# A change to a kernel

A Trainium2 kernel in raw Bass. Each change is traced through the code before it is run; then its result is given, and at the end why.

## The inputs

From the reference program:

~~~python
kernel_name = 'mk_adj_ffn_d2_adj_r2_74f5d0'
~~~

The reference program's inputs, by name, type and shape:

~~~text
x: float32 [4096, 128]
adj: float32 [4096, 4096]
L0_gnn_W_proj: float32 [128, 128]
L0_gnn_b_proj: float32 [128]
L0_gnn_W_gcn: float32 [128, 128]
L0_gnn_b_gcn: float32 [128]
L0_ffn_Wr: float32 [128, 8]
L0_ffn_W1s: float32 [128, 512]
L0_ffn_b1s: float32 [512]
L0_ffn_W2s: float32 [512, 128]
L0_ffn_b2s: float32 [128]
L0_ffn_W1p: float32 [8, 128, 512]
L0_ffn_b1p: float32 [8, 512]
L0_ffn_W2p: float32 [8, 512, 128]
L0_ffn_b2p: float32 [8, 128]
L1_gnn_W: float32 [128, 128]
L1_gnn_b: float32 [128]
L1_gnn_a: float32 [8, 32]
L1_ffn_router_w: float32 [8, 128]
L1_ffn_w1: float32 [8, 341, 128]
L1_ffn_w2: float32 [8, 128, 341]
L1_ffn_w3: float32 [8, 341, 128]
~~~

## The kernel

This version passes the check below. Parts that the changes do not touch are left out, as marked.

~~~python
import concourse.bass as bass
from concourse import mybir
from contextlib import ExitStack
F32 = mybir.dt.float32
BF16 = mybir.dt.bfloat16
ALU = mybir.AluOpType
ACT = mybir.ActivationFunctionType
AX = mybir.AxisListType
P = 128
N = 4096
W = 512
CHUNKS = N // W
TILES = N // P
HEADS = 8
HD = 16
EPS = 1e-5
COLS = HD + 1
PART = 3 * COLS
# ... lines 19 to 27 left out
    def sbuf(self, name, shape, dt=F32):
        return self.stack.enter_context(self.nc.sbuf_tensor(f"{self.stage}_{name}", shape, dt))
    def psum(self, name, shape, dt=F32):
        return self.stack.enter_context(self.nc.psum_tensor(f"{self.stage}_{name}", shape, dt))
    def sem(self, name):
        return self.stack.enter_context(self.nc.semaphore(f"{self.stage}_{name}"))
# ... lines 34 to 42 left out
        x_in, const_ready, mean_ready, centred_ready, square_ready, var_ready = map(
            s.sem, ("x_in", "const_ready", "mean_ready", "centred_ready", "square_ready", "var_ready"))
# ... lines 45 to 101 left out
    UNIT = 4
    UNITS = TILES // UNIT
    RING = 4
    with Scope(nc, "graph") as s:
        xn = s.sbuf("xn", [P, N])
# ... lines 107 to 112 left out
        adj = s.sbuf("adj", [P, RING, UNIT, W])
        sim = s.sbuf("sim", [P, 2, UNIT, W])
        absent = s.sbuf("absent", [P, 2, UNIT, W], BF16)
# ... lines 116 to 122 left out
        adj_in = [s.sem(f"adj_in{r}") for r in range(RING)]
# ... lines 124 to 130 left out
        x_ready = s.sem("x_ready")
        stored, pool_turn = s.sem("stored"), s.sem("pool_turn")
# ... lines 133 to 245 left out
def route(nc, stage, xn_dram, w_router, identity_dram, gates_dram, guard):
    E = 8
    with Scope(nc, stage) as s:
        xn = s.sbuf("xn", [P, N])
# ... lines 250 to 254 left out
        top, total, best1, best2 = (s.sbuf(n, [P, TILES]) for n in ("top", "total", "best1", "best2"))
# ... lines 256 to 258 left out
        loaded, ranked, logits, shifted, powers, step, gates_mm, gates_ready, stored = map(
            s.sem, ("loaded", "ranked", "logits", "shifted", "powers", "step", "gates_mm", "gates_ready", "stored"))
        with nc.Block() as block:
# ... lines 262 to 269 left out
            def _(pe):
                pe.wait_ge(loaded, 48)
                for t in range(TILES):
                    last = nc.tensor.matmul(logit_ps[:, t, :], xn[:, t * P:(t + 1) * P], wr[:, :],
# ... lines 274 to 276 left out
                for c in range(CHUNKS):
                    if c >= 4:
                        pe.wait_ge(gates_ready, c - 3)
                    for t in range(4):
                        last = nc.tensor.transpose(gate_ps[:, c % 4, t * P:(t + 1) * P],
# ... lines 282 to 291 left out
            def _(dve):
                steps = 0
                def done(ins):
                    nonlocal steps
                    steps += 1
                    ins.then_inc(step, 1)
                    dve.wait_ge(step, steps)
# ... lines 299 to 329 left out
def experts(nc, stage, x_dram, xn_dram, gates_dram, w_up, w_down, bias_up, bias_down, shared, widths, x_out):
# ... lines 331 to 336 left out
    with Scope(nc, stage) as s:
# ... lines 338 to 342 left out
        xn = s.sbuf("xn", [P, 2, W])
        gates = s.sbuf("gates", [P, 2, 8, W])
        hid = s.sbuf("hid", [P, 2, BLOCKS, W])
        part = s.sbuf("part", [P, 2, W])
# ... lines 347 to 353 left out
        act_ready = s.sem("act_ready")
        hid_ready = s.sem("hid_ready")
        y_mm = s.sem("y_mm")
        y_taken = s.sem("y_taken")
        summed = s.sem("summed")
        stored = s.sem("stored")
        hidden_done = act_ready if shared else hid_ready
        with nc.Block() as block:
            @block.sync
            def _(sp):
                sp.dma_start(up[:, :, :, :], w_up).then_inc(loaded, 16)
                sp.dma_start(down[:, :, :, :], w_down).then_inc(loaded, 16)
                sp.dma_start(x[:, :], x_dram).then_inc(loaded, 16)
# ... lines 367 to 369 left out
                with sp.Fori(0, CHUNKS // 2) as c2:
                    for cc in range(2):
                        c = c2 * 2 + cc
                        sp.wait_ge(xn_used, c + 1)
                        sp.dma_start(xn[:, cc, :], xn_dram[:, bass.ds(c * W, W)]).then_inc(xn_in[cc], 16)
                        sp.wait_ge(summed, c * EXPERTS + 1)
                        sp.dma_start(gates[:, cc, :, :], gates_dram[:, bass.ds(c * W, W)].rearrange(
                            "(o e) n -> o e n", o=1).broadcast_to([P, 8, W])).then_inc(gates_in[cc], 16)
                sp.wait_ge(summed, CHUNKS * EXPERTS + EXPERTS + 1)
                sp.dma_start(x_out, x[:, :]).then_inc(stored, 16)
                sp.wait_ge(stored, 16)
            @block.tensor
            def _(pe):
                pe.wait_ge(loaded, 16 * (5 if shared else 3))
                def expert_down(c2, q):
                    e = q % EXPERTS
                    pe.wait_ge(y_taken, c2 * PER + (q + 1))
                    for b in range(BLOCKS):
                        pe.wait_ge(hidden_done, c2 * (PER * BLOCKS) + (q * BLOCKS + b + 1 + BLOCKS))
                        last = nc.tensor.matmul(y_ps[:, q % 2, :], down[0:widths[b], e, b, :],
                                                hid[0:widths[b], q % 2, b, :],
                                                start=b == 0, stop=b == BLOCKS - 1)
                    last.then_inc(y_mm, 1)
                with pe.Fori(0, CHUNKS // 2) as c2:
                    for q in range(PER):
# ... lines 395 to 397 left out
                        for b in range(BLOCKS):
# ... lines 399 to 402 left out
                            for i in range(UPS):
                                last = nc.tensor.matmul(up_ps[i][0:widths[b], b, :],
                                                        up[:, i, e, starts[b]:starts[b] + widths[b]],
                                                        xn[:, cc, :], start=True, stop=True)
                            last.then_inc(up_mm, 1)
                        if e == EXPERTS - 1:
                            pe.wait_ge(up_mm, c2 * (PER * BLOCKS) + (q + 1) * BLOCKS)
                            pe.sem_inc(xn_used, 1)
# ... lines 411 to 414 left out
            def _(act):
                act.sem_inc(act_ready, BLOCKS)
                act.wait_ge(loaded, 16 * (5 if shared else 3))
                with act.Fori(0, CHUNKS // 2) as c2:
                    for q in range(PER):
                        e = q % EXPERTS
                        act.wait_ge(y_mm, c2 * PER + (q + 1))
                        for b in range(BLOCKS):
                            act.wait_ge(up_mm, c2 * (PER * BLOCKS) + (q * BLOCKS + b + 1))
                            to, src = hid[0:widths[b], q % 2, b, :], up_ps[0][0:widths[b], b, :]
                            if shared:
                                nc.scalar.activation(to, src, ACT.Gelu,
                                                     bias=bup[0:widths[b], e, b:b + 1]).then_inc(act_ready, 1)
# ... lines 428 to 430 left out
            def _(dve):
                dve.sem_inc(xn_used, 2)
                dve.sem_inc(hid_ready, BLOCKS)
                dve.sem_inc(y_mm, 2)
                dve.sem_inc(y_taken, 2)
                dve.sem_inc(summed, EXPERTS + 1)
                dve.wait_ge(loaded, 16 * (5 if shared else 3))
                def gather_expert(c2, q):
# ... lines 439 to 444 left out
                    if shared and e == 0:
                        nc.vector.tensor_scalar(part[:, q % 2, :], y_ps[:, q % 2, :], bdown[:, 0:1], None,
                                                ALU.add).then_inc(y_taken, 1)
                    elif shared:
                        nc.vector.scalar_tensor_tensor(
                            out=part[:, q % 2, :], in0=y_ps[:, q % 2, :], scalar=bdown[:, e:e + 1],
                            in1=gates[:, cc, e - 1, :], op0=ALU.add, op1=ALU.mult).then_inc(y_taken, 1)
                    else:
                        nc.vector.tensor_tensor(part[:, q % 2, :], y_ps[:, q % 2, :], gates[:, cc, e, :],
                                                ALU.mult).then_inc(y_taken, 1)
                    dve.wait_ge(y_taken, n + 3)
                    dve.wait_ge(summed, n + (EXPERTS + 1))
                    nc.vector.tensor_tensor(xs, xs, part[:, q % 2, :], ALU.add).then_inc(summed, 1)
                with dve.Fori(0, CHUNKS // 2) as c2:
                    for q in range(PER):
                        if not shared:
                            for b in range(BLOCKS):
                                n = c2 * (PER * BLOCKS) + (q * BLOCKS + b + 1)
                                dve.wait_ge(act_ready, n + BLOCKS)
                                h = hid[0:widths[b], q % 2, b, :]
                                nc.vector.tensor_tensor(h, h, up_ps[1][0:widths[b], b, :],
                                                        ALU.mult).then_inc(hid_ready, 1)
                        if q:
                            gather_expert(c2, q - 1)
                    gather_expert(c2, PER - 1)
def attention(nc, x_dram, xn_dram, adj_dram, absent_dram, w_t, bias, a_parent, a_child,
              head_cols, head_blocks, bands, scales, identity_dram, x_out):
    UNIT = 2
    UNITS = TILES // UNIT
    GROUP = 4
    PAIR = 4 * PART
    RING = 3
    with Scope(nc, "attn") as s:
        vz = s.sbuf("vz", [P, TILES, HEADS // 2, PAIR], BF16)
        feats = s.sbuf("feats", [P, TILES, 3, P], BF16)
        gap = s.sbuf("gap", [P, TILES, HEADS])
        cmax = s.sbuf("cmax", [P, HEADS])
        cmax_col = s.sbuf("cmax_col", [P, 1])
        wt, parent_block = s.sbuf("wt", [P, P]), s.sbuf("parent_block", [P, P])
        parent_rep = s.sbuf("parent_rep", [P, HEADS, P])
        bcol, acol, pcol = s.sbuf("bcol", [P, 1]), s.sbuf("acol", [P, 1]), s.sbuf("pcol", [P, 1])
        heads8 = s.sbuf("heads8", [P, HEADS])
        blocks = s.sbuf("blocks", [P, P])
        with Scope(nc, "nodes") as t:
            xn = t.sbuf("xn", [P, N])
            nf_t = t.sbuf("nf_t", [P, N])
            nf = t.sbuf("nf", [P, TILES, P])
            ident = t.sbuf("ident", [P, P])
            child8 = t.sbuf("child8", [P, HEADS])
            child = t.sbuf("child", [P, TILES, HEADS])
            top8, picked = t.sbuf("top8", [P, HEADS]), t.sbuf("picked", [P, HEADS])
            w_v, w_z = t.sbuf("w_v", [P, TILES, HEADS]), t.sbuf("w_z", [P, TILES, HEADS])
            SLAB = 4
            full, rest = (t.sbuf(n, [P, SLAB, HEADS // 2, COLS]) for n in ("full", "rest"))
# ... lines 499 to 502 left out
            loaded, child_const, nf_mm, nf_ready, tr_mm, tr_ready, child_mm, step, reduced, exps = map(
                t.sem, ("loaded", "child_const", "nf_mm", "nf_ready", "tr_mm", "tr_ready", "child_mm", "step",
                        "reduced", "exps"))
            with nc.Block() as block:
# ... lines 507 to 512 left out
                def _(pe):
# ... lines 514 to 520 left out
                    for c in range(CHUNKS):
                        if c >= 4:
                            pe.wait_ge(tr_ready, c - 3)
                        for k in range(4):
                            j = c * 4 + k
                            last = nc.tensor.transpose(tr_ps[:, c % 4, k * P:(k + 1) * P],
                                                       nf_t[:, j * P:(j + 1) * P], ident[:, :])
                        last.then_inc(tr_mm, 1)
                    pe.wait_ge(child_const, 1)
                    for j in range(TILES):
                        last = nc.tensor.matmul(child_ps[:, j, :], nf_t[:, j * P:(j + 1) * P], child8[:, :],
                                                start=True, stop=True)
                    last.then_inc(child_mm, 1)
                @block.scalar
                def _(act):
                    act.wait_ge(loaded, 8 * 16)
                    for c in range(CHUNKS):
                        act.wait_ge(nf_mm, c + 1)
                        nc.scalar.activation(nf_t[:, c * W:(c + 1) * W], nf_ps[:, c % 2, :], ACT.Identity,
                                             bias=bcol[:, 0:1]).then_inc(nf_ready, 1)
                    act.wait_ge(step, 3)
                    nc.scalar.activation(w_v[:, :, :], gap[:, :, :], ACT.Exp, scale=-0.2).then_inc(exps, 1)
                    nc.scalar.activation(w_z[:, :, :], gap[:, :, :], ACT.Exp, scale=-1.0).then_inc(exps, 1)
                @block.gpsimd
                def _(pool):
                    pool.wait_ge(step, 2)
                    nc.gpsimd.partition_all_reduce(cmax[:, :], top8[:, :], P, bass.bass_isa.ReduceOp.max).then_inc(reduced, 1)
                @block.vector
                def _(dve):
                    steps = 0
                    def done(ins):
                        nonlocal steps
                        steps += 1
                        ins.then_inc(step, 1)
                        dve.wait_ge(step, steps)
                    dve.wait_ge(loaded, 8 * 16)
                    nc.vector.tensor_scalar(child8[:, :], heads8[:, :], acol[:, 0:1], None,
                                            ALU.mult).then_inc(child_const, 1)
# ... lines 559 to 584 left out
                    with dve.Fori(0, TILES // SLAB) as slab:
                        n = 0
                        def next_step(ins):
                            nonlocal n
                            n += 1
                            ins.then_inc(step, 1)
                            dve.wait_ge(step, slab * PER + (base + n))
                        rows = bass.ds(slab * SLAB, SLAB)
                        for weight, odd, at in ((w_v, 0, 0), (w_z, 0, PART), (w_z, 1, 2 * PART), (w_v, 1, 3 * PART)):
                            wh = weight[:, rows, odd::2]
                            fh = nf[:, rows, :].rearrange("p t (a b d) -> p t a b d", b=2, d=HD)[:, :, :, odd, :]
                            next_step(nc.vector.tensor_tensor(
                                full[:, :, :, 0:HD], fh, wh.rearrange("p t (a o) -> p t a o", o=1).broadcast_to(
                                    [P, SLAB, HEADS // 2, HD]), ALU.mult))
                            next_step(nc.vector.tensor_scalar(full[:, :, :, HD], wh, 1.0, None, ALU.mult))
                            for part in range(3):
                                to = vz[:, rows, :, at + part * COLS:at + (part + 1) * COLS]
                                next_step(nc.vector.tensor_scalar(to, (full if part == 0 else rest)[:, :, :, :], 1.0, None,
                                                                  ALU.mult))
# ... lines 604 to 609 stand in the diff
            nf_c = t.sbuf("nf_c", [P, W])
# ... lines 611 to 681 stand in the diff
                                                                holes[:, k % 2, j % UNIT, :],
                                                                start=first and part == 0, stop=final_ and part == 2)
                                    if j % UNIT == UNIT - 1:
                                        last.then_inc(holes_used, 1)
                                    pe.wait_ge(edges_ready, c * UNITS + (k + 3))
                                for pr in range(2):
# ... lines 688 to 694 stand in the diff
                                                            vz[:, j, 2 * g + i // 2, at:at + 2 * PART],
# ... lines 696 to 718 stand in the diff
                    with pool.Fori(0, CHUNKS) as c:
                        for k in range(UNITS):
                            pool.wait_ge(adj_in[k % 2], c * (UNITS // 2 * 16) + (k // 2 + 1) * 16)
                            pool.wait_ge(holes_used, c * UNITS + (k + 1))
                            pool.wait_ge(edges_ready, c * UNITS + (k + 1))
                            pool.sem_inc(pool_turn, 1)
                            nc.gpsimd.tensor_scalar(holes[:, k % 2, :, :], adj[:, k % 2, :, :], 0.0, None,
# ... lines 726 to 816 stand in the diff
    x1, x2, x3 = (scratch(f"x{i}", [P, N]) for i in (1, 2, 3))
    xn = [scratch(f"xn{i}", [P, N]) for i in range(4)]
    gates = [scratch(f"gates{i}", [8, N]) for i in range(2)]
    absent = scratch("absent", [1, N])
    layer_norm(nc, "norm0", a["x_t"], xn[0])
    filtered_graph(nc, a["x_t"], xn[0], a["adj"], a["w_proj"], a["b_proj"], a["w_gcn"], a["b_gcn"], x1, absent)
    layer_norm(nc, "norm1", x1, xn[1])
    route(nc, "route0", xn[1], a["w_router0"], a["identity"], gates[0], None)
    experts(nc, "ffn0", x1, xn[1], gates[0], a["up0"], a["down0"], a["bias_up0"], a["bias_down0"],
            True, [P] * 4, x2)
    layer_norm(nc, "norm2", x2, xn[2])
    attention(nc, x2, xn[2], a["adj"], absent, a["w_attn"], a["b_attn"], a["a_parent"], a["a_child"],
              a["head_cols"], a["head_blocks"], a["bands"], a["scales"], a["identity"], x3)
    layer_norm(nc, "norm3", x3, xn[3])
    route(nc, "route1", xn[3], a["w_router1"], a["identity"], gates[1], 1e-9)
    experts(nc, "ffn1", x3, xn[3], gates[1], a["up1"], a["down1"], None, None, False, [P, P, 85], out)
def kernel(**inputs):
    import numpy as np
    import concourse.bacc as bacc
# ... lines 836 to 839 left out
    for part in range(3):
        for blk in range(2):
            r = blk * PART + part * COLS
            for kind in range(3):
                sign = 1.0 if kind == 2 or (kind == 0) == (blk == 0) else -1.0
                at = P - HD + (HD if kind == 2 and blk == 1 else 0)
# ... lines 846 to 886 left out
~~~

## The check

Each version is built for the chip and then run in the instruction-level simulator with its race detector on. The run must end, and the outputs must be finite and agree with the reference within bounds. A version can fail by a data race, a semaphore race, a deadlock, NaN or inf, wrong values, a read of memory that it has not written, or a refusal by the build. The simulator fills memory that was never written with NaN and refuses most reads of bytes that still belong to an earlier tile.

## Change 1, to the kernel above

~~~diff
--- before.py
+++ after.py
@@ -604,6 +604,13 @@
                                 if part < 2:
                                     next_step(nc.vector.tensor_tensor(
                                         rest[:, :, :, :], (full if part == 0 else rest)[:, :, :, :], to, ALU.subtract))
+        EVENTS = 14
+        TAIL_NUM, TAIL_DEN, P_FEAT, U_LATE, NUM, DEN, FEATS, U_EARLY = 1, 2, 3, 4, 8, 9, 10, 11
+        RAW = 2
+        BY_ACT = (2, 3)
+        BIG = 2.0 ** 64
+        def event(c, e):
+            return c * EVENTS + (3 + e)
         with Scope(nc, "rows") as t:
             band = t.sbuf("band", [P, 6, SELW])
             xn, x, absent = t.sbuf("xn", [P, W]), t.sbuf("x", [P, W]), t.sbuf("absent", [P, W])
@@ -611,71 +618,122 @@
             adj = t.sbuf("adj", [P, 2, UNIT, W])
             holes = t.sbuf("holes", [P, 2, UNIT, W], BF16)
             edges = t.sbuf("edges", [P, TILES, W], BF16)
+            raw = t.sbuf("raw", [P, RAW, max(BY_ACT), W], BF16)
             picked = t.sbuf("picked", [P, RING, GROUP, W], BF16)
             u = t.sbuf("u", [P, HEADS, W])
             rho = t.sbuf("rho", [P, 2, W])
             scale_vz = t.sbuf("scale_vz", [P, 2])
+            big_gap = t.sbuf("big_gap", [P, TILES, HEADS])
             sums = t.sbuf("sums", [P, GROUP, W])
             zsums = t.sbuf("zsums", [P, 2, W])
-            total = t.sbuf("total", [P, 2, 2, W])
-            q_ps = t.psum("q_ps", [P, W])
+            hole_sum = t.sbuf("hole_sum", [P, W])
+            scales_i = t.sbuf("scales_i", [P, 2, W])
+            total = t.sbuf("total", [P, 2, W])
+            misc_ps = t.psum("misc_ps", [P, W])
             sel_ps = t.psum("sel_ps", [P, GROUP, W])
             hole_ps = t.psum("hole_ps", [P, W])
             pair_ps = t.psum("pair_ps", [P, 2, W])
-            high, low, gamma, eps = (sums[:, i, :] for i in range(GROUP))
-            const_in, chunk_in, x_in, stored = map(t.sem, ("const_in", "chunk_in", "x_in", "stored"))
+            const_in, chunk_in, x_in, big_ready, pool_turn = map(
+                t.sem, ("const_in", "chunk_in", "x_in", "big_ready", "pool_turn"))
             adj_in = [t.sem(f"adj_in{i}") for i in range(2)]
+            stored = t.sem("stored")
             holes_ready = t.sem("holes_ready")
             holes_used = t.sem("holes_used")
-            edges_ready, picked_ready, q_mm, q_taken = map(t.sem, ("edges_ready", "picked_ready", "q_mm", "q_taken"))
+            edges_ready = t.sem("edges_ready")
+            raw_ready = t.sem("raw_ready")
+            picked_ready = t.sem("picked_ready")
             step_mm = t.sem("step_mm")
+            misc_mm = t.sem("misc_mm")
+            misc_taken = t.sem("misc_taken")
             rho_ready = t.sem("rho_ready")
-            sums_ready, zsums_ready, tot_mm, tot_ready, final, x_ready = map(
-                t.sem, ("sums_ready", "zsums_ready", "tot_mm", "tot_ready", "final", "x_ready"))
-            exps_ready, pool_turn = t.sem("exps_ready"), t.sem("pool_turn")
-            QS = 2 + HEADS
-            FINAL = 10
+            sums_ready = t.sem("sums_ready")
+            zsums_ready = t.sem("zsums_ready")
+            bounds_ready, scales_ready = t.sem("bounds_ready"), t.sem("scales_ready")
+            final = t.sem("final")
+            x_ready = t.sem("x_ready")
+            FINAL = 7
+            def u_taken(c, g):
+                if g == 1:
+                    return event(c, NUM)
+                return event(c, TAIL_NUM) if not isinstance(c, int) else 1 + 5
+            def each_chunk(eng, run, after):
+                run(0, False)
+                with eng.Fori(1, CHUNKS) as c:
+                    run(c, True)
+                after(CHUNKS)
             with nc.Block() as block:
                 @block.sync
                 def _(sp):
+                    def load_adj(chunk, c, k):
+                        sp.wait_ge(holes_ready, c * UNITS + (k + 1))
+                        sp.dma_start(adj[:, k % 2, :, :], adj_dram[chunk, :, (k % UNITS) * UNIT:(k % UNITS + 1) * UNIT, :]
+                                     ).then_inc(adj_in[k % 2], 16)
+                    def load_last(c):
+                        cs = bass.ds((c - 1) * W, W)
+                        sp.wait_ge(stored, c * 16)
+                        sp.dma_start(x[:, :], x_dram[:, cs]).then_inc(x_in, 16)
+                        sp.wait_ge(x_in, c * 32 - 16)
+                        sp.dma_start(absent[:, :], absent_dram[:, cs].broadcast_to([P, W])).then_inc(x_in, 16)
+                    def store_last(c):
+                        sp.wait_ge(x_ready, c + 1)
+                        sp.dma_start(x_out[:, bass.ds((c - 1) * W, W)], x[:, :]).then_inc(stored, 16)
+                    def run(c, tail):
+                        following = (c + 1) % CHUNKS
+                        sp.wait_ge(misc_mm, event(c, -2))
+                        sp.dma_start(xn[:, :], xn_dram[:, bass.ds(following * W, W)]).then_inc(chunk_in, 16)
+                        for k in range(2, UNITS):
+                            load_adj(c, c, k)
+                            if k == 3 and tail:
+                                load_last(c)
+                        load_adj(following, c, UNITS)
+                        load_adj(following, c, UNITS + 1)
+                        if tail:
+                            store_last(c)
+                    def after(c):
+                        load_last(c)
+                        store_last(c)
+                        sp.wait_ge(stored, CHUNKS * 16 + 16)
+                        for i in range(2):
+                            sp.wait_ge(adj_in[i], (CHUNKS * UNITS // 2 + 1) * 16)
+                        sp.wait_ge(chunk_in, (CHUNKS + 1) * 16)
                     sp.dma_start(band[:, :, :], bands).then_inc(const_in, 16)
                     sp.dma_start(scale_vz[:, :], scales).then_inc(const_in, 16)
-                    with sp.Fori(0, CHUNKS) as c:
-                        cs = bass.ds(c * W, W)
-                        sp.wait_ge(x_ready, c + 1)
-                        sp.dma_start(xn[:, :], xn_dram[:, cs]).then_inc(chunk_in, 16)
-                        sp.wait_ge(stored, c * 16 + 16)
-                        sp.dma_start(x[:, :], x_dram[:, cs]).then_inc(x_in, 16)
-                        sp.wait_ge(x_in, c * 32 + 16)
-                        sp.dma_start(absent[:, :], absent_dram[:, cs].broadcast_to([P, W])).then_inc(x_in, 16)
-                        for k in range(UNITS):
-                            sp.wait_ge(holes_ready, c * UNITS + (k + 1))
-                            sp.dma_start(adj[:, k % 2, :, :],
-                                         adj_dram[c, :, k * UNIT:(k + 1) * UNIT, :]).then_inc(adj_in[k % 2], 16)
-                        sp.wait_ge(x_ready, c + 1 + 1)
-                        sp.dma_start(x_out[:, cs], x[:, :]).then_inc(stored, 16)
-                    sp.wait_ge(stored, CHUNKS * 16 + 16)
+                    sp.dma_start(xn[:, :], xn_dram[:, 0:W]).then_inc(chunk_in, 16)
+                    load_adj(0, 0, 0)
+                    load_adj(0, 0, 1)
+                    each_chunk(sp, run, after)
                 @block.tensor
                 def _(pe):
-                    pe.wait_ge(const_in, 32)
-                    with pe.Fori(0, CHUNKS) as c:
-                        pe.wait_ge(chunk_in, c * 16 + 16)
-                        pe.wait_ge(q_taken, c * QS + 1)
-                        nc.tensor.matmul(q_ps[:, :], wt[:, :], xn[:, :], start=True, stop=True).then_inc(q_mm, 1)
-                        for h in range(HEADS):
-                            pe.wait_ge(q_taken, c * QS + (h + 1) + 1)
-                            nc.tensor.matmul(q_ps[:, :], parent_rep[:, h, :], nf_c[:, :],
-                                             start=True, stop=True).then_inc(q_mm, 1)
+                    def through_misc(number, w, rhs):
+                        pe.wait_ge(misc_taken, number)
+                        nc.tensor.matmul(misc_ps[:, :], w, rhs, start=True, stop=True).then_inc(misc_mm, 1)
+                    def gather(c, e, g, nd, at):
+                        if at == 0:
+                            pe.wait_ge(misc_taken, event(c, e))
+                        for i in ((0, 1), (2, 3), (4, 5))[at]:
+                            if i < GROUP:
+                                off = (HEADS - 1 - (GROUP * g + i)) * HD
+                                w, rhs = band[0:2 * PART, 2 * (i % 2) + nd, off:off + P], sums[0:2 * PART, i, :]
+                            else:
+                                off = (HEADS - 1 - (GROUP * g + 2 * (i - GROUP))) * HD
+                                w, rhs = band[0:2 * PART, 4 + nd, off:off + P], zsums[0:2 * PART, i - GROUP, :]
+                            last = nc.tensor.matmul(misc_ps[:, :], w, rhs, start=i == 0, stop=i == 5)
+                        if at == 2:
+                            last.then_inc(misc_mm, 1)
+                    def gather_when_ready(c, n, e, g, at, nd):
+                        if at == 0 and nd == 0:
+                            pe.wait_ge(sums_ready, n * GROUP + (GROUP + 2))
+                            pe.wait_ge(zsums_ready, n + 2)
+                        gather(c, e, g, nd, at)
+                    def run(c, tail):
                         for g in range(2):
                             n = c * 2 + g
-                            if g == 0:
-                                pe.wait_ge(x_ready, c + 1)
-                            pe.wait_ge(tot_ready, n + 1)
-                            pe.wait_ge(sums_ready, n * GROUP + 1)
                             for j in range(TILES):
                                 first, final_ = j == 0, j == TILES - 1
+                                if first:
+                                    pe.wait_ge(zsums_ready, n + 1)
+                                k = j // UNIT
                                 if g == 0:
-                                    k = j // UNIT
                                     pe.wait_ge(holes_ready, c * UNITS + (k + 3))
                                     for part in range(3):
                                         last = nc.tensor.matmul(hole_ps[:, :], feats[:, j, part, :],
@@ -688,7 +746,9 @@
                                     nc.tensor.matmul(pair_ps[0:2 * PART, pr, :],
                                                      vz[:, j, 2 * g + pr, PART:3 * PART], edges[:, j, :],
                                                      start=first, stop=final_)
-                                pe.wait_ge(picked_ready, n * TILES + (j + 1) + 1)
+                                if first:
+                                    pe.wait_ge(sums_ready, n * GROUP + 2)
+                                pe.wait_ge(picked_ready, n * TILES + (j + 1 + RAW))
                                 for i in range(GROUP):
                                     at = (i % 2) * 2 * PART
                                     last = nc.tensor.matmul(sel_ps[0:2 * PART, i, :],
@@ -696,23 +756,32 @@
                                                             picked[:, j % RING, i, :],
                                                             start=first, stop=final_)
                                 last.then_inc(step_mm, 1)
-                            pe.wait_ge(zsums_ready, n + 1)
-                            pe.wait_ge(sums_ready, n * GROUP + GROUP + 1)
-                            for nd in range(2):
-                                for i in range(GROUP):
-                                    at = (HEADS - 1 - (GROUP * g + i)) * HD
-                                    nc.tensor.matmul(pair_ps[:, nd, :],
-                                                     band[0:2 * PART, 2 * (i % 2) + nd, at:at + P],
-                                                     sums[0:2 * PART, i, :], start=i == 0, stop=False)
-                                for pr in range(2):
-                                    at = (HEADS - 1 - (GROUP * g + 2 * pr)) * HD
-                                    last = nc.tensor.matmul(pair_ps[:, nd, :],
-                                                            band[0:2 * PART, 4 + nd, at:at + P],
-                                                            zsums[0:2 * PART, pr, :], start=False, stop=pr == 1)
-                                last.then_inc(tot_mm, 1)
-                        pe.wait_ge(q_taken, c * QS + (HEADS + 1) + 1)
-                        nc.tensor.matmul(q_ps[:, :], parent_block[:, :], nf_c[:, :],
-                                         start=True, stop=True).then_inc(q_mm, 1)
+                                if g == 1 or tail:
+                                    e = NUM if g == 1 else TAIL_NUM
+                                    if j in (3, 4, 5):
+                                        gather_when_ready(c, n - 1, e, 1 - g, j - 3, 0)
+                                    if j in (8, 9, 10):
+                                        gather_when_ready(c, n - 1, e + 1, 1 - g, j - 8, 1)
+                                if j == 13:
+                                    if g == 0:
+                                        through_misc(event(c, P_FEAT), parent_block[:, :], nf_c[:, :])
+                                    else:
+                                        pe.wait_ge(chunk_in, c * 16 + 32)
+                                        through_misc(event(c, FEATS), wt[:, :], xn[:, :])
+                                if j in (16, 19, 22, 25):
+                                    i = (j - 16) // 3
+                                    through_misc(event(c, (U_LATE, U_EARLY)[g] + i),
+                                                 parent_rep[:, GROUP * (1 - g) + i, :], nf_c[:, :])
+                    def after(c):
+                        for nd in range(2):
+                            for at in range(3):
+                                gather_when_ready(c, c * 2 - 1, TAIL_NUM + nd, 1, at, nd)
+                    pe.wait_ge(const_in, 32)
+                    pe.wait_ge(chunk_in, 16)
+                    through_misc(1, wt[:, :], xn[:, :])
+                    for i in range(GROUP):
+                        through_misc(2 + i, parent_rep[:, i, :], nf_c[:, :])
+                    each_chunk(pe, run, after)
                 @block.gpsimd
                 def _(pool):
                     pool.sem_inc(holes_ready, 2)
@@ -726,91 +795,165 @@
                                                     ALU.is_equal).then_inc(holes_ready, 1)
                 @block.scalar
                 def _(act):
-                    act.sem_inc(edges_ready, 2)
-                    act.wait_ge(const_in, 32)
-                    with act.Fori(0, CHUNKS) as c:
-                        act.wait_ge(q_mm, c * QS + 1)
-                        nc.scalar.activation(nf_c[:, :], q_ps[:, :], ACT.Identity, bias=bcol[:, 0:1]).then_inc(q_taken, 1)
-                        act.wait_ge(picked_ready, c * (2 * TILES) + 1)
-                        for h in range(HEADS):
-                            act.wait_ge(q_mm, c * QS + (h + 2))
-                            nc.scalar.activation(u[:, h, :], q_ps[:, :], ACT.Relu,
-                                                 bias=cmax[:, h:h + 1]).then_inc(q_taken, 1)
-                        for k in range(UNITS):
-                            act.wait_ge(step_mm, c * (2 * TILES) + (k + 1) * UNIT)
-                            act.wait_ge(holes_ready, c * UNITS + (k + 3))
-                            nc.scalar.activation(edges[:, k * UNIT:(k + 1) * UNIT, :], holes[:, k % 2, :, :],
-                                                 ACT.Copy, bias=1.0, scale=-1.0).then_inc(edges_ready, 1)
+                    def take_feats(number):
+                        act.wait_ge(misc_mm, number)
+                        nc.scalar.activation(nf_c[:, :], misc_ps[:, :], ACT.Identity,
+                                             bias=bcol[:, 0:1]).then_inc(misc_taken, 1)
+                    def take_u(number, h):
+                        act.wait_ge(misc_mm, number)
+                        nc.scalar.activation(u[:, h, :], misc_ps[:, :], ACT.Relu,
+                                             bias=cmax[:, h:h + 1]).then_inc(misc_taken, 1)
+                    def make_rho(n, g, i):
+                        act.wait_ge(sums_ready, n * GROUP + (i + 1))
+                        nc.scalar.activation(rho[:, i % 2, :], u[:, GROUP * g + i, :], ACT.Exp,
+                                             scale=scale_vz[:, i % 2:i % 2 + 1]).then_inc(rho_ready, 1)
+                    def close_group(c, n, g):
+                        act.wait_ge(step_mm, n * TILES + 2 * TILES)
+                        act.wait_ge(misc_mm, event(c, DEN if g == 1 else TAIL_DEN))
+                        if g == 0:
+                            act.wait_ge(x_ready, c + 1)
+                            nc.scalar.copy(hole_sum[:, :], hole_ps[:, :])
+                        nc.scalar.copy(zsums[0:2 * PART, :, :],
+                                       pair_ps[0:2 * PART, :, :]).then_inc(zsums_ready, 1)
+                        make_rho(n, g, 2)
+                        make_rho(n, g, 3)
+                    def run(c, tail):
                         for g in range(2):
                             n = c * 2 + g
-                            act.wait_ge(q_taken, c * QS + (HEADS + 1) + 1)
-                            for i in range(GROUP):
-                                act.wait_ge(sums_ready, n * GROUP + max(i - 1, 0) + 1)
-                                nc.scalar.activation(rho[:, i % 2, :], u[:, GROUP * g + i, :], ACT.Exp,
-                                                     scale=scale_vz[:, i % 2:i % 2 + 1]).then_inc(rho_ready, 1)
-                                if i == 1:
-                                    act.wait_ge(step_mm, n * TILES + 2 * TILES)
-                                    act.wait_ge(tot_mm, n * 2 + 1)
-                                    nc.scalar.copy(zsums[0:2 * PART, :, :],
-                                                   pair_ps[0:2 * PART, :, :]).then_inc(zsums_ready, 1)
-                            act.wait_ge(tot_mm, n * 2 + 2 + 1)
-                            act.wait_ge(x_ready, c + 1)
-                            nc.scalar.copy(total[:, g, :, :], pair_ps[:, :, :]).then_inc(tot_ready, 1)
-                        act.wait_ge(final, c * FINAL + 2)
-                        nc.scalar.activation(gamma, low, ACT.Exp, scale=0.2).then_inc(exps_ready, 1)
-                        nc.scalar.activation(eps, high, ACT.Exp, scale=-1.0).then_inc(exps_ready, 1)
+                            act.wait_ge(misc_taken, u_taken(c, g))
+                            for j in range(TILES):
+                                act.wait_ge(picked_ready, n * TILES + (j + 1))
+                                for i in range(BY_ACT[g]):
+                                    h = GROUP * g + GROUP - BY_ACT[g] + i
+                                    last = nc.scalar.activation(raw[:, j % RAW, i, :], u[:, h, :], ACT.Relu,
+                                                                bias=big_gap[:, j, h:h + 1], scale=-BIG)
+                                last.then_inc(raw_ready, 1)
+                                if j == 2:
+                                    if g == 1:
+                                        close_group(c, n - 1, 0)
+                                    elif tail:
+                                        close_group(c - 1, n - 1, 1)
+                                if g == 1 and j in (8, 13):
+                                    nd = (j - 8) // 5
+                                    act.wait_ge(misc_mm, event(c, NUM + nd))
+                                    nc.scalar.copy(total[:, nd, :], misc_ps[:, :]).then_inc(misc_taken, 1)
+                                if g == 1 and j == 16:
+                                    take_feats(event(c, FEATS))
+                                if j in (19, 22, 25, 28):
+                                    i = (j - 19) // 3
+                                    take_u(event(c, (U_LATE, U_EARLY)[g] + i), GROUP * (1 - g) + i)
+                                if g == 0 and j == 20:
+                                    act.wait_ge(bounds_ready, c + 1)
+                                    act.wait_ge(misc_taken, event(c, P_FEAT + 1))
+                                    nc.scalar.activation(scales_i[:, 0, :], scales_i[:, 0, :], ACT.Exp,
+                                                         scale=0.2).then_inc(scales_ready, 1)
+                                    nc.scalar.activation(scales_i[:, 1, :], scales_i[:, 1, :], ACT.Exp,
+                                                         scale=-1.0).then_inc(scales_ready, 1)
+                                if j in (29, 30):
+                                    make_rho(n, g, j - 29)
+                    def after(c):
+                        close_group(c - 1, c * 2 - 1, 1)
+                    act.wait_ge(const_in, 32)
+                    act.wait_ge(big_ready, 1)
+                    take_feats(1)
+                    for i in range(GROUP):
+                        take_u(2 + i, i)
+                    each_chunk(act, run, after)
                 @block.vector
                 def _(dve):
-                    for one in (x_ready, q_taken, sums_ready, tot_ready, tot_mm, picked_ready):
-                        dve.sem_inc(one, 1)
-                    dve.sem_inc(stored, 16)
-                    dve.sem_inc(holes_used, 2)
-                    dve.sem_inc(step_mm, TILES)
-                    with dve.Fori(0, CHUNKS) as c:
+                    def make_edges(c, k):
+                        dve.wait_ge(holes_ready, c * UNITS + (k + 3))
+                        dve.wait_ge(step_mm, c * (2 * TILES) + (k + 1) * UNIT)
+                        nc.vector.tensor_scalar(edges[:, k * UNIT:(k + 1) * UNIT, :], holes[:, k % 2, :, :],
+                                                -1.0, 1.0, ALU.mult, ALU.add).then_inc(edges_ready, 1)
+                    def take_sums(c, n, g):
+                        dve.wait_ge(step_mm, n * TILES + 2 * TILES)
+                        dve.wait_ge(misc_mm, event(c, DEN if g == 1 else TAIL_DEN))
+                        for i in range(GROUP):
+                            dve.wait_ge(rho_ready, n * GROUP + (i + 1))
+                            nc.vector.tensor_tensor(sums[0:2 * PART, i, :], sel_ps[0:2 * PART, i, :],
+                                                    rho[0:2 * PART, i % 2, :], ALU.mult).then_inc(sums_ready, 1)
+                    def finish(c, part):
+                        done = (c - 1) * FINAL
+                        both = zsums[:, :, :]
+                        if part in (0, 1):
+                            if part == 0:
+                                dve.wait_ge(misc_taken, event(c - 1, DEN + 1))
+                            dve.wait_ge(misc_mm, event(c, TAIL_NUM + part))
+                            nc.vector.tensor_tensor(total[:, part, :], total[:, part, :], misc_ps[:, :],
+                                                    ALU.add).then_inc(misc_taken, 1)
+                        elif part == 2:
+                            dve.wait_ge(misc_taken, event(c, TAIL_DEN + 1))
+                            dve.wait_ge(scales_ready, c * 2)
+                            dve.wait_ge(x_in, c * 32)
+                            for nd in range(2):
+                                nc.vector.tensor_tensor(total[:, nd, :], total[:, nd, :], scales_i[:, 0, :],
+                                                        ALU.mult).then_inc(final, 1)
+                            nc.vector.tensor_tensor(both[:, 1, :], absent[:, :], scales_i[:, 1, :],
+                                                    ALU.mult).then_inc(final, 1)
+                        elif part == 3:
+                            dve.wait_ge(zsums_ready, c * 2 + 1)
+                            nc.vector.tensor_tensor(both[:, 0, :], hole_sum[:, :], scales_i[:, 1, :],
+                                                    ALU.mult).then_inc(final, 1)
+                        elif part == 4:
+                            dve.wait_ge(final, done + 4)
+                            nc.vector.tensor_tensor(total[:, :, :], total[:, :, :], both, ALU.add).then_inc(final, 1)
+                        elif part == 5:
+                            dve.wait_ge(final, done + 5)
+                            nc.vector.reciprocal(total[:, 1, :], total[:, 1, :]).then_inc(final, 1)
+                        elif part == 6:
+                            dve.wait_ge(final, done + 6)
+                            nc.vector.tensor_tensor(total[:, 0, :], total[:, 0, :], total[:, 1, :],
+                                                    ALU.mult).then_inc(final, 1)
+                        else:
+                            dve.wait_ge(final, done + 7)
+                            nc.vector.tensor_tensor(x[:, :], x[:, :], total[:, 0, :], ALU.add).then_inc(x_ready, 1)
+                    def run(c, tail):
                         for g in range(2):
                             n = c * 2 + g
-                            dve.wait_ge(q_taken, c * QS + (1 + GROUP + GROUP * g) + 1)
+                            mine = GROUP - BY_ACT[g]
+                            dve.wait_ge(misc_taken, u_taken(c, g))
                             for j in range(TILES):
                                 if g == 0 and j % UNIT == 0:
+                                    if j == 0:
+                                        make_edges(c, 0)
+                                    if j // UNIT + 1 < UNITS:
+                                        make_edges(c, j // UNIT + 1)
                                     dve.wait_ge(edges_ready, c * UNITS + (j // UNIT + 3))
                                 dve.wait_ge(step_mm, n * TILES + (j + TILES - RING + 1))
-                                for i in range(GROUP):
+                                for i in range(mine):
                                     h = GROUP * g + i
-                                    last = nc.vector.scalar_tensor_tensor(
+                                    nc.vector.scalar_tensor_tensor(
                                         out=picked[:, j % RING, i, :], in0=u[:, h, :], scalar=gap[:, j, h:h + 1],
                                         in1=edges[:, j, :], op0=ALU.is_lt, op1=ALU.mult)
-                                last.then_inc(picked_ready, 1)
-                            dve.wait_ge(step_mm, n * TILES + 2 * TILES)
-                            dve.wait_ge(tot_mm, n * 2 + 1)
-                            for i in range(GROUP):
-                                dve.wait_ge(rho_ready, n * GROUP + (i + 1))
-                                nc.vector.tensor_tensor(sums[0:2 * PART, i, :], sel_ps[0:2 * PART, i, :],
-                                                        rho[0:2 * PART, i % 2, :], ALU.mult).then_inc(sums_ready, 1)
-                        steps = 0
-                        def done(ins):
-                            nonlocal steps
-                            steps += 1
-                            ins.then_inc(final, 1)
-                            dve.wait_ge(final, c * FINAL + steps)
-                        dve.wait_ge(tot_mm, c * 4 + 4 + 1)
-                        dve.wait_ge(q_mm, c * QS + QS)
-                        done(nc.vector.tensor_scalar(high, q_ps[:, :], cmax_col[:, 0:1], 0.0, ALU.add, ALU.max))
-                        done(nc.vector.tensor_scalar(low, q_ps[:, :], cmax_col[:, 0:1], 0.0, ALU.add, ALU.min))
-                        dve.sem_inc(q_taken, 1)
-                        dve.wait_ge(tot_ready, c * 2 + 2 + 1)
-                        done(nc.vector.tensor_tensor(total[:, 0, :, :], total[:, 0, :, :], total[:, 1, :, :], ALU.add))
-                        dve.wait_ge(exps_ready, c * 2 + 2)
-                        for nd in range(2):
-                            done(nc.vector.tensor_tensor(total[:, 0, nd, :], total[:, 0, nd, :], gamma, ALU.mult))
-                        dve.wait_ge(x_in, c * 32 + 32)
-                        done(nc.vector.tensor_tensor(high, hole_ps[:, :], eps, ALU.mult))
-                        done(nc.vector.tensor_tensor(low, absent[:, :], eps, ALU.mult))
-                        done(nc.vector.tensor_tensor(total[:, 0, :, :], total[:, 0, :, :], sums[:, 0:2, :], ALU.add))
-                        done(nc.vector.reciprocal(total[:, 0, 1, :], total[:, 0, 1, :]))
-                        done(nc.vector.tensor_tensor(total[:, 0, 0, :], total[:, 0, 0, :], total[:, 0, 1, :], ALU.mult))
-                        dve.wait_ge(x_ready, c + 1)
-                        nc.vector.tensor_tensor(x[:, :], x[:, :], total[:, 0, 0, :], ALU.add).then_inc(x_ready, 1)
-                        assert steps == FINAL
+                                dve.wait_ge(raw_ready, n * TILES + (j + 1))
+                                nc.vector.tensor_tensor(
+                                    picked[:, j % RING, mine:GROUP, :], raw[:, j % RAW, 0:BY_ACT[g], :],
+                                    edges[:, j:j + 1, :].broadcast_to([P, BY_ACT[g], W]),
+                                    ALU.min).then_inc(picked_ready, 1)
+                                if j == 2:
+                                    if g == 1:
+                                        take_sums(c, n - 1, 0)
+                                    elif tail:
+                                        take_sums(c - 1, n - 1, 1)
+                                if g == 0 and tail and j in (8, 13, 14, 15, 17, 18, 19, 21):
+                                    finish(c, (8, 13, 14, 15, 17, 18, 19, 21).index(j))
+                                if g == 0 and j == 16:
+                                    dve.wait_ge(misc_mm, event(c, P_FEAT))
+                                    nc.vector.tensor_scalar(scales_i[:, 0, :], misc_ps[:, :], cmax_col[:, 0:1], 0.0,
+                                                            ALU.add, ALU.min).then_inc(bounds_ready, 1)
+                                    nc.vector.tensor_scalar(scales_i[:, 1, :], misc_ps[:, :], cmax_col[:, 0:1], 0.0,
+                                                            ALU.add, ALU.max).then_inc(misc_taken, 1)
+                    def after(c):
+                        take_sums(c - 1, c * 2 - 1, 1)
+                        for part in range(8):
+                            finish(c, part)
+                    for one, start in ((x_ready, 1), (misc_taken, 1), (zsums_ready, 1), (sums_ready, 2),
+                                       (picked_ready, RAW), (stored, 16), (holes_used, 2), (edges_ready, 2),
+                                       (step_mm, TILES)):
+                        dve.sem_inc(one, start)
+                    nc.vector.tensor_scalar(big_gap[:, :, :], gap[:, :, :], BIG, None, ALU.mult).then_inc(big_ready, 1)
+                    each_chunk(dve, run, after)
 def network(nc, a, out):
     def scratch(name, shape):
         return nc.dram_tensor(name, shape, F32, kind="Internal").ap()
~~~

### Trace

1. Hunks, in order.
 - Constants: `EVENTS = 14`, the event offsets, `RAW = 2`, `BY_ACT = (2, 3)`, `BIG`, and `event(c, e)`.
 - Buffers: `raw`, `big_gap`, `hole_sum`, `scales_i` are added; `total` shrinks; `q_ps` becomes `misc_ps`. Semaphores `misc_mm`, `misc_taken`, `raw_ready`, `bounds_ready`, `scales_ready` and `big_ready` are added.
 - Sync: `xn` and two adjacency units are prefetched, and the loads and stores of `x` and `absent` move one chunk later.
 - Tensor: the projections and gathers are threaded through `misc_ps` inside the tile loop. Group-start waits are on `zsums_ready` and `sums_ready`.
 - Scalar: it makes part of the mask into `raw`, and closes a group at `j == 2` of the following group.
 - Vector: it makes `edges`, merges `raw` into `picked`, takes sums after `j == 2` of the following group, and finishes the previous chunk in pieces.

2. Space. Attention has RING = 3, UNIT = 2, UNITS = 16. The outer tensors need 52224 (`vz`) + 24576 (`feats`) + about 6.7 KB of small ones, roughly 83.5 KB. SELW is in a left-out line; with 240 assumed, the rows scope needs about 121.5 KB. The sum near 205000 bytes stays some 8000 below 208 KiB, but it rests on that assumption. PSUM is 1 + 4 + 1 + 2 = 8 banks, which fits exactly.

3. Does the event numbering hold? The prologue runs events 1 to 5. Chunk 0 has P_FEAT 6, U_LATE 7 to 10, NUM 11, DEN 12, FEATS 13, U_EARLY 14 to 17. Chunk 1 starts with TAIL_NUM = 14 + 4 = 18. `misc_taken` starts at 1, so `wait_ge(misc_taken, number)` means that number - 1 events have been taken. `u_taken` gives 6 for chunk 0 and c*14+4 later for g = 0, and c*14+11 for g = 1. All match. The last in-loop event is 115 and `after(8)` asks for 116.

4. Does the `xn` prefetch overwrite a live operand? Chunk 0 waits `misc_mm >= 1`, after the first projection. Chunk 1 waits for 15, and FEATS of chunk 0 was event 13. PE's `chunk_in` wait is c*16+32, the prologue plus c+1 loads. `nf_c` is rewritten only after FEATS, which follows both P_FEAT and U_LATE on the in-order matmul queue. These close.

5. Adjacency: `load_adj` for unit k waits `holes_ready >= c*16+k+1`. With start 2 that means unit k-2 is consumed. The two prefetched units use k = 16 and 17, indexing units 0 and 1 of the following chunk. Slots and counts match Pool's waits.

6. Chunk 0, start of g = 0. PE waits `zsums_ready >= 1` and `sums_ready >= 2`; the initial increments give exactly those. DVE calls `make_edges(0, 0)` and `make_edges(0, 1)` at j = 0, then `make_edges(0, 2)` at j = 2. The third needs Pool's unit 2, which waits `holes_used >= 3`; start 2, so PE must have finished tile 1's hole matmuls. PE passes tile 0 because no earlier sums are owed, so chunk 0 advances.

7. Group 1 of chunk 0, n = 1. PE's first tile waits `zsums_ready >= 2`. ACT reaches `j == 2` with `picked_ready >= 35`, which start 2 plus 33 picks supplies, and closes group 0. PE then waits `sums_ready >= 6`. DVE takes group 0's sums after its j = 2 pick. That pick needs `step_mm >= 32 + 2 + 32 - 3 + 1 = 64`, supplied by start 32 plus 32 finished steps. No `make_edges` runs in g = 1, so this closes and `sums_ready` becomes 6.

8. Does the same hand-over work from chunk 0 into chunk 1? There c = 1, g = 0, n = 2. ACT closes group 1 at its j = 2: it needs `picked_ready >= 67`, which is DVE's pick of tile 0. That pick needs only edges unit 0, though `make_edges(1, 1)` precedes it. Pool's unit 1 waits `holes_used >= 18`, and start 2 plus chunk 0's 16 gives 18. ACT therefore raises `zsums_ready` to 3 and PE enters tile 0.

9. PE tile 0 issues hole and pair matmuls, then meets
 `if first: pe.wait_ge(sums_ready, n * GROUP + 2)`, a wait for 10. The value is 2 start + 4 for group 0 = 6. Group 1's four increments come from `take_sums(c - 1, n - 1, 1)`, placed under `if j == 2` after the pick of tile 2.

10. DVE j = 0 and j = 1 can complete: rings and `raw` suffice without a PE step of this group. At j = 2, before the pick, `make_edges(c, j // UNIT + 1)` is `make_edges(1, 2)`. Its wait is `holes_ready >= 16 + 5 = 21`. Start 2 plus 19 units means Pool must finish chunk 1's unit 2.

11. Pool at c = 1, k = 2 waits `holes_used >= 16 + 3 = 19`. The supply is 2 + 16 = 18 until PE executes
 `if j % UNIT == UNIT - 1: last.then_inc(holes_used, 1)` at tile 1 of chunk 1. PE is an in-order instruction stream and is held in tile 0 at the wait of step 9, so tile 1's hole matmuls are never issued.

12. Could another increment break it? `holes_used` has only the initial `(holes_used, 2)` and PE's increment. `sums_ready` has only the start of 2 and `take_sums`. `holes_ready` has Pool's start of 2 and its units. The cycle is: DVE waits for Pool unit 2, Pool waits for PE tile 1, PE waits for DVE's group 1 sums, and those sums stand behind the DVE wait. ACT's close helps only `zsums_ready` and the rho values. No timing avoids it.

13. Remaining places. `total` is guarded by ACT's wait on `x_ready` in the g = 0 close. `zsums` as scratch in `finish` is guarded by `misc_taken` past TAIL_DEN. `scales_i` is overwritten at j = 16 after its reads at j = 14 and 15. The mask `min(relu(BIG*(gap - u)), edges)` gives 0 or the edge for ordinary gaps. In chunk 0 the raw slots are ordered by `picked_ready` starting at RAW, and P_FEAT's second VectorE read carries `misc_taken` behind the first on a queue that the Trainium skill calls strict FIFO. No earlier fault shows.

14. Weighing: space and event counts appear sound, and no race was found in chunk 0. The circular wait at the start of chunk 1 holds on every schedule. The forecast is that the run stalls there, with PE at `sums_ready >= 10`, DVE at `holes_ready >= 21` and Pool at `holes_used >= 19`.

Verdict before the run: it deadlocks (chance of passing: 3 in 100).

### Result

The version failed with a data race.

~~~text
RaceCondition: Single-core race (core 0)
WRITE(rows_picked) without proper synchronization with prior op READ(rows_picked) which is PE instruction #1598, but this WRITE is only synchronized with PE instructions through #1592.
Prior Instruction I-3576 :  PE Matmult wait:S[rows_picked_ready]>=33 out=[dt.float32@rows_sel_ps_set:[[2048, 102], [1, 512]]] in=[dt.bfloat16@rows_picked_set:[[6144, 128], [1, 512]], dt.bfloat16@attn_vz_set+24480:[[26112, 128], [1, 102]]] start_tensor_calc=False stop_tensor_calc=False tile_size=(128, 128) tile_position=(0, 0) 
Current Instruction I-5912 : DVE TensorScalarPtr wait:S[rows_step_mm]>=62 out=[dt.bfloat16@rows_picked_set:[[6144, 128], [1, 512]]] in=[dt.float32@rows_u_set+2048:[[4096, 128], [1, 512]], dt.float32@attn_gap_set+4:[[256, 128], [1, 1]], dt.bfloat16@rows_edges_set:[[16384, 128], [1, 512]]] op0=AluOpType.is_lt reverse0=False op1=AluOpType.mult reverse1=False apply_transpose=False is_tensor_scalar_addr=False is_scalar_tensor_tensor=True is_tensor_tensor_scan=False negate_second_output=False 
~~~

## Trying a fix

The message has DVE overwriting `picked` while PE may still read it. PE's wait for 33 is tile 30 of n = 0, slot 30 % 3 = 0. DVE's wait for 62 is n = 1, j = 0, also slot 0, and 62 less the start of 32 covers tiles 0 to 29 only. RING = 3 does not divide 32: j = 0 needs 63, j = 1 needs 64. Formerly sums, taken after the whole group, hid this; the change moved them behind `if j == 2`. A repair can raise the first two waits; a fourth slot would cost space. The same placement carries the deadlock of steps 9 to 12, which this race preceded: the sums must precede `make_edges(c, 2)`, so they move behind tile 1.

~~~diff
--- before.py
+++ after.py
@@ -921,5 +921,5 @@
                                         make_edges(c, j // UNIT + 1)
                                     dve.wait_ge(edges_ready, c * UNITS + (j // UNIT + 3))
-                                dve.wait_ge(step_mm, n * TILES + (j + TILES - RING + 1))
+                                dve.wait_ge(step_mm, n * TILES + (j + TILES - RING + 1 + (1 if j < TILES % RING else 0)))
                                 for i in range(mine):
                                     h = GROUP * g + i
@@ -932,5 +932,5 @@
                                     edges[:, j:j + 1, :].broadcast_to([P, BY_ACT[g], W]),
                                     ALU.min).then_inc(picked_ready, 1)
-                                if j == 2:
+                                if j == 1:
                                     if g == 1:
                                         take_sums(c, n - 1, 0)
~~~

The waits become 63 and 64 at n = 1; at n = 0 they are 31 and 32, met by the start of 32. Sums after tile 1 need ACT's close at its tile 2, which needs only DVE's pick of tile 0, so both advance, PE leaves tile 0, and Pool's unit 2 follows. Buffers and counts stay. The remaining risk is a fault in later chunks or in the mask's values that the early stop hid. Chance of passing: 82 in 100.

The patched version failed with a data race.

~~~text
RaceCondition: Single-core race (core 0)
WRITE(rows_scales_i) without proper synchronization with prior op READ(rows_scales_i) which is DVE instruction #855, but this WRITE is only synchronized with DVE instructions through #853.
Prior Instruction I-6320 : DVE TensorTensor out=[dt.float32@rows_total_set+512:[[1024, 128], [1, 512]]] in=[dt.float32@rows_total_set+512:[[1024, 128], [1, 512]], dt.float32@rows_scales_i_set:[[1024, 128], [1, 512]]] op=AluOpType.mult  update:S[rows_final]++1
[cut]
~~~

### A second try, on top of the first

The picked race and the stall are gone; this run passed into chunk 1 and shows a fault they hid. The message is cut before the writer. The reader, #855, is the second multiply of `finish` part 2, at j = 14. The writer must be DVE itself at j = 16, refilling `scales_i[:, 0, :]`: its `raw_ready` wait leads through ACT and `picked_ready` to tile 14's merge. Counting back over two multiplies, that merge is #853. Nothing there waits for part 2, nor for part 3, whose read of `scales_i[:, 1, :]` precedes the second refill. Trace step 13 took program order as enough. A repair can wait for all four `final` increments of parts 2 and 3; a wait only before part 4, at j = 17, is too late.

~~~diff
--- before.py
+++ after.py
@@ -939,4 +939,6 @@
                                 if g == 0 and tail and j in (8, 13, 14, 15, 17, 18, 19, 21):
                                     finish(c, (8, 13, 14, 15, 17, 18, 19, 21).index(j))
+                                if g == 0 and j == 16 and tail:
+                                    dve.wait_ge(final, (c - 1) * FINAL + 4)
                                 if g == 0 and j == 16:
                                     dve.wait_ge(misc_mm, event(c, P_FEAT))
~~~

In chunk c the count of `final` after part 3 is (c - 1) * 7 + 4, all issued by j = 15, so the wait is met and covers every reader of both halves. Chunk 0 has no such readers and gets no wait. The other reuses of `total`, `zsums`, `rho`, `u` and `x` recount as closed by semaphores. What remains is an unseen fault after j = 16 of chunk 1, or values out of bounds. Chance of passing: 84 in 100.

The patched version passed the check.

The patched version passed in the simulator and was not run on a chip. The patch cures the `picked` race and the stall, but the run does not prove each hunk alone. DVE now waits for one more PE tile at j = 0 and at j = 1. "which needs only DVE's pick of tile 0" is too narrow: `close_group` also waits for `step_mm`, for `misc_mm` and, for group 0, for `x_ready`, and its two `make_rho` calls wait for `sums_ready`. After the pick of tile 0 the waits for `step_mm`, `misc_mm` and `x_ready` need no further work from DVE, though PE may still have to finish the last tile of the old group; those for `sums_ready` need DVE's first two sums of that group.

## Why change 1 failed

A reused slot must wait for its own last reader. `j % RING` restarts in each group, and 32 is not a multiple of 3, so the constant distance of `RING` steps is wrong across the boundary. The rule is the code's arithmetic plus the checker's need for a wait. In the passing kernel DVE first met `dve.wait_ge(step_mm, n * TILES + 2 * TILES)` at the end of each group.

The Trainium skill's architecture overview says engines run in parallel and synchronize only through semaphores, so a chip could feed PE overwritten masks.

The stall has its own rule: sums that PE needs before tile 1 may not stand behind a DVE wait that tile 1 must feed.

The fault in `scales_i` is one of the checker's order: a rewrite after a read on the same engine, here VectorE, also needs a wait, direct or through other engines, that reaches that read, or an explicit drain. The former kernel's `done` waited after each step. The added wait answers that rule. The Trainium skill's page on PSUM calls the VectorE queue strict FIFO, and the readers stand several instructions ahead of the rewrite on it, so the message shows a missing wait and not a wrong value on a chip.

The trace in hindsight. Step 7 left out the deciding test, though its counts hold. It tested the ring wait only for "group 0's sums after its j = 2 pick", where 64 covers everything, and never put j = 0 or j = 1 into `n * TILES + (j + TILES - RING + 1)` beside `j % RING`. Step 10's "rings and `raw` suffice" is right about progress, since no PE step of the new group is needed, but it does not ask which tile last used the slot. Step 13's claim that no earlier fault shows is false, and so is step 14's forecast that the run stalls: it ended earlier, at the race.

The cycle of steps 9 to 12 recounts correctly. It lies in chunk 1, and no run showed it, because the race in chunk 0 came first. The patched version lacks it: its `j == 1` lets `take_sums` run before `make_edges(1, 2)`, while `close_group` may stay at ACT's `j == 2`.

Step 13 also rested the rewrite of `scales_i` on program position, naming no wait, and the second run refused that.

To carry over. When a change moves a full-group wait past the start of the next group, check each first trip's ring slot against the last tile that used it, especially where the tile count is not a multiple of the ring.
